# A change to a kernel

A Trainium2 kernel in raw Bass. Each change is traced through the code before it is run; then its result is given, and at the end why.

## The inputs

The reference program's inputs, by name, type and shape:

~~~text
x: float32 [1250, 512]
src: int32 [41250]
dst: int32 [41250]
L0_gnn_W1_l: float32 [512, 512]
L0_gnn_b1: float32 [512]
L0_gnn_W1_r: float32 [512, 512]
L0_gnn_W2_l: float32 [512, 512]
L0_gnn_b2: float32 [512]
L0_gnn_W2_r: float32 [512, 512]
L0_ffn_router_w1: float32 [128, 512]
L0_ffn_router_b1: float32 [128]
L0_ffn_router_w2: float32 [8, 128]
L0_ffn_router_b2: float32 [8]
L0_ffn_norm_s_w: float32 [512]
L0_ffn_norm_s_b: float32 [512]
L0_ffn_norm_t_w: float32 [512]
L0_ffn_norm_t_b: float32 [512]
L0_ffn_sp_in_w: float32 [4, 1536, 512]
L0_ffn_sp_in_b: float32 [4, 1536]
L0_ffn_sp_out_w: float32 [4, 512, 512]
L0_ffn_sp_out_b: float32 [4, 512]
L0_ffn_tq_w: float32 [4, 512, 512]
L0_ffn_tq_b: float32 [4, 512]
L0_ffn_tk_w: float32 [4, 512, 512]
L0_ffn_tk_b: float32 [4, 512]
L0_ffn_tv_w: float32 [4, 512, 512]
L0_ffn_tv_b: float32 [4, 512]
L0_ffn_tp_w: float32 [4, 512, 512]
L0_ffn_tp_b: float32 [4, 512]
L0_ffn_cross_in_w: float32 [1536, 512]
L0_ffn_cross_in_b: float32 [1536]
L0_ffn_cross_out_w: float32 [512, 512]
L0_ffn_cross_out_b: float32 [512]
L0_ffn_norm_mlp_w: float32 [512]
L0_ffn_norm_mlp_b: float32 [512]
L0_ffn_mlp_w1: float32 [2048, 512]
L0_ffn_mlp_b1: float32 [2048]
L0_ffn_mlp_w2: float32 [512, 2048]
L0_ffn_mlp_b2: float32 [512]
~~~

## The kernel

This version passes the check below. Parts that the changes do not touch are left out, as marked.

~~~python
from collections import namedtuple
from contextlib import ExitStack
import concourse.bass as bass
from concourse import mybir
F32 = mybir.dt.float32
F32R = mybir.dt.float32r
BF16 = mybir.dt.bfloat16
I32 = mybir.dt.int32
ALU = mybir.AluOpType
ACT = mybir.ActivationFunctionType
AX = mybir.AxisListType
ds = bass.ds
T, D, H, HD, NEXP = 1250, 512, 8, 64, 4
P = 125
NT = T // P
KC = D // 128
E = 41250
EC = E // P
EQ, EJ = 110, 3
EG = 4
NG = -(-EC // EG)
EP = EG * NG
WD = 20
WK = WD * NT
TA = T + WD
# ... lines 26 to 28 left out
BANK = 512
# ... lines 30 to 32 left out
DCH = [(0, 418), (418, 416), (834, 416)]
NPC = len(DCH) * KC
# ... lines 35 to 51 left out
def Sems(make, prefix, names):
    names = names.split()
    return namedtuple(prefix, names)(*[make(f"{prefix}_{n}") for n in names])
class Chain:
    def __init__(self, eng, sem, base=0):
        self.eng, self.sem, self.base, self.n = eng, sem, base, 0
    def __call__(self, ins):
        self.n += 1
        ins.then_inc(self.sem, 1)
        self.eng.wait_ge(self.sem, self.base + self.n)
class Attn:
    def __init__(self, turn, causal):
        self.turn, self.causal = turn, causal
        self.S = NT // 2 if causal else NT
# ... lines 66 to 72 left out
        self.cum = [sum(len(r) for r in self.runs[:k]) for k in range(self.S + 1)]
# ... lines 74 to 83 left out
    def parts(self, n):
# ... lines 85 to 88 left out
        at = P * (big + 1)
        at += at % 2
        if at < 2 * BANK < at + P * (small + 1) and P * (small + 1) <= BANK:
            at = 2 * BANK
        return [(big, 0, big + 1, 0), (small, at, small + 1, big + 1)]
    def runs_of(self, k):
        found = []
        for bank, (j0, count) in enumerate(self.spans):
            for part, (_, _, blocks, first) in enumerate(self.parts(k)):
                lo, hi = max(j0, first), min(j0 + count, first + blocks)
                if lo < hi:
                    found.append((bank, part, lo, hi))
# ... lines 101 to 105 left out
    def run(self, n, bank):
        upto = sum(1 for r in self.runs[n % self.S] if r[0] <= bank)
# ... lines 108 to 121 left out
    def chunks(self, m):
        found = []
        for at, (pair, offset, count) in enumerate(self.pairs_of(m)):
            for c in range(count):
                s = 1 if self.causal and c == count - 1 else 0
                found.append((c, offset + 252 * c + 126 * s, 252 * at + 126 * s, 252 - 126 * s, c == 0, c == count - 1))
# ... lines 128 to 152 left out
def gnn_ffn_program(nc, x, src, dst, weights, qkv_bias, out_bias, row_bias, ln_cols, mlp_b1,
                    router_w1, router_w2, router_b1, router_b2, out):
    with ExitStack() as ctx:
        def sb(name, shape, dt=F32):
            return ctx.enter_context(nc.sbuf_tensor(name, shape, dt))
        def sem(name):
            return ctx.enter_context(nc.semaphore(name))
        F = sb("F", [128, 22872])
# ... lines 161 to 185 left out
        ps = ctx.enter_context(nc.psum_tensor("ps", [128, 8, BANK], F32))
# ... lines 187 to 192 left out
        AT = F[:, 0:NT * TA].rearrange("p (h d) -> p h d", h=NT)
        RW = rows(F[:, 12700:17820])
        ZT = cols(F[:, 17872:22872])
        XA = rows(F[:, 0:5120])
        e_base = 12700
        def eview(off, n, parts=P):
            return F[0:parts, e_base + off:e_base + off + n]
# ... lines 200 to 212 left out
        lowest = tb[0:P, 764:764 + NG]
        first_d = tb[0:1, 848:848 + NG].bitcast(I32)
        key_b = tb[0:P, 932:932 + EP].bitcast(BF16).rearrange("p (g c u) -> p g c u", c=EG, u=2)
        lo_b = (tb[0:P, 1264:1264 + (EG - EA) * NG].bitcast(BF16)
                .rearrange("p (g c u) -> p g c u", c=EG - EA, u=2))
        top = tb[0:1, 1430:1432]
        highest, ten = eview(2546, NG, P), eview(2630, NG, P)
        spans, above = eview(2714, NG, 1), eview(2800, NG - 8, 1)
        z_base = 17872
        def zview(off, r, g, c):
            return (F[0:P, z_base + off:z_base + off + r * g * c // 2].bitcast(BF16)
                    .rearrange("p (r g c) -> p r g c", r=r, g=g))
        oh_key = zview(0, RING, EG, WK)
        oh_lo = zview(RING * EG * WK // 2, RING, EG, 128)
        sq_lo = zview(RING * EG * (WK + 128) // 2, 2, EA, 128)
        QK = F[:, 0:10000].rearrange("p (j m t) -> p j m t", j=2, m=KC)
        V = rows(F[:, 10000:15120])
        XR = cols(F[:, 10000:15000])
        PW = F[:, 15120:17872].rearrange("p (b t) -> p b t", b=2)
        PB = PW[:, :, 0:T]
        ACC = rows(F[:, 0:5120])
        XL = rows(F[:, 4880:10000])
        YL = V
        w1r = w_raw[:, 0, :]
        w2r = F[:, 17820:17828]
        y_sum = brow[0:P, :]
        RT = cols(F[:, 12700:17700])
# ... lines 240 to 245 stand in the diff
        rsum = TB[0:P, 2, 0:4 * NT].rearrange("p (a n) -> p a n", a=2)
        rinv = TB[0:P, 2, 4 * NT:6 * NT]
        ngm = TB[0:P, 2, 64:68]
        comb = [TB[0:HD, b, 0:504] for b in range(2)]
        X0 = (cols(R[:, 0:5000]), cols(R[:, 5000:10000]))
        X1 = (cols(R[:, 10000:15000]), cols(R[:, 15000:20000]))
        Y = (rows(R[:, 10000:15120]), rows(R[:, 15120:20240]))
        AS = [[R[0:P, 20240 + 1250 * p + 625 * h:20240 + 1250 * p + 625 * h + 625]
               .rearrange("p (c d) -> p c d", c=5) for h in range(2)] for p in range(2)]
        HB = 12096
        AC = [R[0:P, 20240 + 418 * i:20658 + 418 * i] for i in range(5)]
        QSH = [R[:, HB:HB + 1250], R[:, HB + 1250:HB + 2500]]
        QSL = [R[:, HB + 2500:HB + 3750], R[:, HB + 3750:HB + 5000]]
        KS = [R[:, HB + 5000:HB + 6250], R[:, HB + 6250:HB + 7500]]
        VS = [R[0:P, HB + 7500 + 1280 * b:HB + 8780 + 1280 * b].rearrange("p (c n) -> p c n", c=NT) for b in range(2)]
        KT = R[:, HB + 10060:HB + 10374]
        K_CUTS = [slice(lo, min(lo + 314, T)) for lo in range(0, T, 314)]
        ident_r = R[0:P, HB + 10374:HB + 10374 + P + 1]
        mask_r = R[0:P, HB + 10500:HB + 10500 + P + 2]
# ... lines 265 to 272 left out
        def probs(K, m, p, offset, width):
            at = (2 * p + m % 2) * K.W + offset
            return R[0:P, at:at + width]
        def probs_run(K, n, p, part, lo, hi):
            m, (i, _, _, first) = K.group_of(n), K.parts(n)[part]
            offset, count = [(o, c) for pair, o, c in K.pairs_of(m) if not K.causal or pair == i // 2][0]
            return (probs(K, m, p, offset, 252 * count).rearrange("p (c s t) -> p c s t", s=2, t=P + 1)
                    [:, lo - first:hi - first, i % 2, 0:P])
        deg_d = nc.dram_tensor("deg_d", [NT, P], F32, kind="Internal").ap()
        mm_d = nc.dram_tensor("mm_d", [2, EC], F32, kind="Internal").ap()
        x1_d = nc.dram_tensor("x1_d", [NT, P, D], F32, kind="Internal").ap()
        zt_d = nc.dram_tensor("zt_d", [128, KC, T], F32, kind="Internal").ap()
        xt_d = nc.dram_tensor("xt_d", [128, KC, T], F32, kind="Internal").ap()
        qc_d = nc.dram_tensor("qc_d", [128, KC, T], F32, kind="Internal").ap()
        def passes(eng):
            widest = eng.value_load(flags[0:1, 1:2], min_val=0, max_val=T - 1)
            return eng.snap((widest * 205) >> 12)
        const_ok, small_in, w_split, w_used = (sem(n) for n in ("const_ok", "small_in", "w_split", "w_used"))
        w_in = [sem("w_in0"), sem("w_in1")]
        ln_names = "var std nrm tr ev lk"
# ... lines 293 to 299 stand in the diff
        pj = {n: Sems(sem, "prod_" + n, names) for n, names in
              dict(g="ps a v", qk="a", v="ps v", u="a v t", uc="ps v", m1="a v t", m2="ps a v").items()}
        A = Sems(sem, "att", "qin0 qin1 cut scores negmax exp tr hi lo pv inv ihi ilo bc bot post norm lk")
        KS_, KT_, KC_ = Attn(0, False), Attn(1, True), Attn(2, False)
        KT_.after(KS_)
        KC_.after(KT_)
        ag = [Sems(sem, f"agg{n}", "hi lo pe cnt dv") for n in range(2)]
        e = Sems(sem, "edge", "in_ lk tr mm mmd mmi base flags ev")
        key_ready, lo_sq, lo_ready, oh_used, at_zero, at_added = (
            sem(n) for n in ("key_ready", "lo_sq", "lo_ready", "oh_used", "at_zero", "at_added"))
        far = Sems(sem, "far", "lk ready used added")
        at_done = sem("at_done")
        r = Sems(sem, "router", "in_ sums tr col h he l i lk")
        bcol_in = [sem(f"bcol_in{i}") for i in range(4)]
        ocol_in = [sem(f"ocol_in{i}") for i in range(2)]
        row_in, row_free, xr_in, qc_st, qc_in, zt_in, x1_st, fin, out_st, biasq, mask_ok, ysum, xa_in, x_sum, xl_in, zt_st, held = (
            sem(n) for n in ("row_in", "row_free", "xr_in", "qc_st", "qc_in", "zt_in", "x1_st", "fin", "out_st",
                             "biasq", "mask_ok", "ysum", "xa_in", "x_sum", "xl_in", "zt_st", "held"))
        unit_ok, acc_ok = sem("unit_ok"), sem("acc_ok")
        def inverse_part(K, part):
            i0, i1, views = spread_views(K)[part]
# ... lines 321 to 325 left out
        def _(eng):
            def load_units(unit, count, dram):
                for j in range(count):
# ... lines 329 to 341 left out
                        for half in range(2):
                            for j, t in ((0, QSL), (1, KS)):
                                eng.dma_start(t[b][64 * half:64 * half + 64, :].bitcast(F32),
                                              QK[64 * b:64 * b + 64, j, hp, :]
                                              ).then_inc((A.qin0, A.qin1)[b], 16)
            eng.dma_start(s_i, src.rearrange("(q r) -> q r", q=EQ)).then_inc(e.in_, 16)
            eng.dma_start(d_i, dst.rearrange("(q r) -> q r", q=EQ)).then_inc(e.in_, 16)
            for n, (lo, hi) in enumerate(X_LOADS):
                eng.dma_start(XA[0:P, lo:hi, :], x[lo:hi, :, :].rearrange("i p f -> p i f")).then_inc(x_in[n], 16)
            eng.dma_start(lncol[:], ln_cols[:, 0:6, :]).then_inc(small_in, 16)
            eng.dma_start(b1g, ln_cols[:, 6, :]).then_inc(small_in, 16)
            eng.dma_start(b1col[:], mlp_b1).then_inc(small_in, 16)
            eng.dma_start(rt[:, 0:1], router_b1).then_inc(small_in, 16)
            eng.dma_start(rt[0:1, 8:16], router_b2).then_inc(small_in, 16)
            eng.wait_ge(e.mm, 2)
            eng.dma_start(mm_d.rearrange("m (q j) -> q m j", j=EJ), mm2.rearrange("q (m j) -> q m j", m=2)
                          ).then_inc(e.mmd, 16)
            eng.wait_ge(e.mmd, 16)
            for m in range(2):
# ... lines 361 to 367 stand in the diff
                          allow_slow_non_contiguous=True).then_inc(deg.mem, 16)
            eng.wait_ge(deg.mem, 32)
            eng.wait_ge(sp["h"].lo, NPC)
            for i in range(NT):
                eng.dma_start(x_again[i], x[i, :, :]).then_inc(xa_in, 16)
            eng.wait_ge(w_split, 30)
            eng.dma_start(w1r, router_w1).then_inc(r.in_, 16)
            eng.dma_start(w2r, router_w2).then_inc(r.in_, 16)
            with eng.Fori(0, NT) as i:
                eng.wait_ge(ysum, i + 1)
                eng.dma_start(x1_d[ds(i, 1), :, :].rearrange("a p f -> p (a f)"),
                              RW[0:P, ds(i, 1), :].rearrange("p a f -> p (a f)")).then_inc(x1_st, 16)
            eng.wait_ge(x1_st, 16 * NT)
            eng.wait_ge(r.i, 2)
            e_s = eng.value_load(idx_i[0:1, 0:1], min_val=0, max_val=NEXP - 1)
            load_units(UNIT["qs"], 2, e_s * 16 + S0)
            e_t = eng.value_load(idx_i[0:1, 1:2], min_val=0, max_val=NEXP - 1)
            eng.dma_start(bcol[:], qkv_bias[ds(e_s, 1), :, :].rearrange("a p c -> p (a c)")).then_inc(bcol_in[0], 16)
            eng.dma_start(ocol[:], out_bias[ds(e_s, 1), :, :].rearrange("a p c -> p (a c)")).then_inc(ocol_in[0], 16)
# ... lines 387 to 441 left out
        def _(eng):
# ... lines 443 to 450 left out
            for t, step, count in ((iota_b, 1, WK), (rt[0:1, 16:20], -1, 4)):
                eng.iota(t, pattern=[[step, count]], base=4 if step < 0 else 0, channel_multiplier=0,
# ... lines 453 to 457 left out
            eng.memset(F[0:P, 5120:NT * TA], 0.0).then_inc(at_zero, 1)
            eng.memset(ones_sq, 1.0).then_inc(at_zero, 1)
            def hi_part(to, a):
                return eng.tensor_tensor(to, a, zero[0:to.shape[0], :].to_broadcast(list(to.shape)), ALU.add)
# ... lines 462 to 478 left out
            def spread(K, hp):
                q = K.pairs0 + hp
                eng.wait_ge(A.inv, q + 1)
                if hp:
                    eng.wait_ge(A.bc, 3 * q)
                for part in range(2):
                    hi, lo, value = inverse_part(K, part)
                    eng.tensor_tensor(hi, value, zero[0:P, :].unsqueeze(2).unsqueeze(3).to_broadcast(list(hi.shape)),
                                      ALU.add).then_inc(A.ihi, 1)
                    eng.wait_ge(A.ihi, 2 * q + part + 1)
                    eng.tensor_tensor(lo, value, hi.bitcast(F32), ALU.subtract).then_inc(A.ilo, 1)
            def unit_r():
                eng.wait_ge(x1_st, 16 * NT)
                hi_part(ident_r[:, 0:P], ident[0:P, 0:P]).then_inc(unit_ok, 1)
                eng.tensor_tensor(ident_r[:, P:P + 1], zero[0:P, :], zero[0:P, :], ALU.add).then_inc(unit_ok, 1)
# ... lines 494 to 500 left out
            def residual_rows():
# ... lines 502 to 504 left out
                for i in range(NT):
# ... lines 506 to 509 left out
                    eng.tensor_tensor(y, y, brow[0:P, :], ALU.add).then_inc(y_ready, 1)
# ... lines 511 to 514 left out
            def cut_heads(K):
                for hp in range(H // 2):
                    for b in range(2):
# ... lines 518 to 523 left out
                        for part, sl in enumerate(K_CUTS):
                            keys, top_ = KS[b][64:128, sl], KT[64:128, 0:sl.stop - sl.start]
                            eng.tensor_tensor(top_, keys.bitcast(F32), zero[64:128, :].to_broadcast(list(top_.shape)),
                                              ALU.add).then_inc(A.cut, 1)
                            eng.wait_ge(A.cut, n0 + 2 + 2 * part)
                            eng.tensor_tensor(keys, keys.bitcast(F32), top_.bitcast(F32), ALU.subtract
                                              ).then_inc(A.cut, 1)
                            eng.wait_ge(A.cut, n0 + 3 + 2 * part)
# ... lines 532 to 539 left out
                        eng.sem_inc(held, 1)
                        eng.wait_ge(pj["v"].v, NT * (K.turn + 1))
                        vh = V[0:P, :, 128 * hp + 64 * b:128 * hp + 64 * b + 64]
                        eng.tensor_copy(VS[b][:, :, 0:64], vh).then_inc(A.cut, 1)
                        eng.wait_ge(A.cut, n0 + 12)
                        eng.sem_inc(held, 1)
                        eng.tensor_tensor(VS[b][:, :, 64:128], vh, VS[b][:, :, 0:64].bitcast(F32), ALU.subtract
                                          ).then_inc(A.cut, 1)
                    if hp:
                        if hp == 1:
                            eng.wait_ge(w_used, UNIT[("us", "ut", "uc")[K.turn]])
                        spread(K, hp - 1)
                u = UNIT[("us", "ut", "uc")[K.turn]]
                cut_units(u, u + ahead(K))
                if K.turn == 2:
                    residual_rows()
                eng.wait_ge(A.bc, 3 * (K.pairs0 + H // 2))
            eng.wait_ge(const_ok, 12)
            cut_units(0, 4)
# ... lines 559 to 565 stand in the diff
                eng.wait_ge(pj["g"].v, G1N + NT + i + 1)
                eng.sem_inc(held, 1)
                rw = RW[0:P, i, :]
                eng.tensor_tensor(rw, rw, x_again[i], ALU.add).then_inc(x_sum, 1)
            cut_units(UNIT["qs"], UNIT["us"])
            unit_r()
            cut_heads(KS_)
            cut_units(UNIT["us"] + ahead(KS_), UNIT["ut"])
            cut_heads(KT_)
            cut_units(UNIT["ut"] + ahead(KT_), UNIT["uc"])
            cut_heads(KC_)
            cut_units(UNIT["uc"] + ahead(KC_), UNIT["mlp"])
            for i in range(NT):
                tk = slice(P * i, P * i + P)
                eng.wait_ge(ln3.ev, i + 3)
                eng.tensor_tensor(X0[0][:, :, tk], ZT[:, :, tk], zero[:, :].unsqueeze(2).to_broadcast([128, KC, P]),
                                  ALU.add).then_inc(sp["m"].hi, 1)
            with eng.Fori(0, 2 * NQ) as q:
                for s in range(4):
                    cut_unit(q * 4 + (UNIT["mlp"] + s), s)
        @block.tensor
        def _(eng):
# ... lines 588 to 599 left out
            def product_cols(J, unit, X, free, n0=0, k_ready=None, k0=0, last=None, rows=None, tiles=None):
                for m in range(4):
                    eng.wait_ge(w_split, 2 * (unit + m) + 2)
                    if not isinstance(n0, int) or n0 + m >= 2:
                        eng.wait_ge(free, n0 + m - 1)
# ... lines 605 to 608 left out
                    def part(k, lo, n):
                        wk = slice(128 * k, 128 * k + 128)
                        return three(flat(m % 2)[:, lo:lo + n], w_hi[:, m, wk], w_lo[:, m, wk],
                                     X[0][:, k, lo:lo + n], X[1][:, k, lo:lo + n], k == 0, k == KC - 1)
                    if m == 0 and k_ready is not None:
                        for k in range(KC):
                            eng.wait_ge(k_ready, k0 + k + 1)
                            for lo, n in CHUNKS:
                                ins = part(k, lo, n)
                    else:
                        for lo, n in CHUNKS:
                            if m == 0 and tiles is not None:
                                eng.wait_ge(tiles, -(-(lo + n) // P))
                            for k in range(KC):
                                ins = part(k, lo, n)
                    ins.then_inc(w_used, 1)
            def product_part(J, i, k, unit, X, free, n0=0, ready=None, k0=0):
                if k == 0 and (not isinstance(n0, int) or n0 + i >= 2):
                    eng.wait_ge(free, n0 + i - 1)
# ... lines 628 to 632 left out
                ins = three(ps[0:P, 6 + i % 2, :], X[0][:, k, tk], X[1][:, k, tk],
# ... lines 634 to 641 left out
            def product_tile(J, i, unit, X, free, n0=0, ready=None, k0=0):
                for k in range(KC):
                    product_part(J, i, k, unit, X, free, n0, ready, k0)
            def product_rows(J, unit, X, free, n0=0, ready=None, k0=0, again=False, evicted=None,
                             chunks=None, held_at=()):
                for lo, hi in BLOCKS:
                    for k in range(KC):
                        if k == 0 and chunks is not None:
                            eng.wait_ge(chunks, KC * sum(1 for at, n in DCH if at < P * hi))
# ... lines 651 to 654 left out
                        for i in range(lo, hi):
                            tk = slice(P * i, P * i + P)
                            if k == 0 and i >= 8:
                                eng.wait_ge(free, n0 + i - 7)
                            elif k == 0 and again:
                                eng.wait_ge(free, n0 - NT + (i + 9 if i < 2 else i + 1))
                            if k == 0 and i in (2, 5) and evicted is not None:
                                eng.wait_ge(evicted[0], evicted[1] - (1 if i == 2 else 0))
                            for tile, came, count in held_at:
                                if k == 0 and i == tile:
                                    eng.wait_ge(came, count)
                            ins = three(ps[0:P, bank_of(i), :], X[0][:, k, tk], X[1][:, k, tk],
# ... lines 667 to 673 left out
            def piece(n, k):
                m, (lo, count) = n // len(DCH), DCH[n % len(DCH)]
                if k == 0:
                    eng.wait_ge(w_split, 2 * (UNIT["g1r"] + m) + 2)
                    eng.wait_ge(pj["g"].v, NT + n - 1)
                wk = slice(128 * k, 128 * k + 128)
                ins = three(ps[:, pair_bank(n), 0:count], w_hi[:, m, wk], w_lo[:, m, wk],
                            X0[0][:, k, lo:lo + count], X0[1][:, k, lo:lo + count], k == 0, k == KC - 1)
                if k == KC - 1:
                    ins.then_inc(pj["g"].ps, 1)
                    if n % len(DCH) == len(DCH) - 1:
                        eng.wait_ge(pj["g"].ps, NT + n + 1)
                        eng.sem_inc(w_used, 1)
            def gather_cols(nlo):
                A = ag[0]
                for c, (lo, n) in enumerate(DCH):
                    for k in range(NT):
                        s = NT * c + k
                        eng.wait_ge(A.hi, s + 1)
                        to = [ps[:, (4 * c + m) % 8, 0:n] for m in range(KC)]
# ... lines 694 to 700 stand in the diff
                            for m in range(KC):
                                eng.matmul(to[m], Y[0][0:P, k, feats[m]], AC[4][:, 0:n], start=False, stop=False)
                        for m in range(KC):
# ... lines 704 to 714 stand in the diff
                eng.wait_ge(key_ready, g + 1)
                if g >= 4:
                    eng.wait_ge(at_added, g - 3)
                for c in range(EG):
                    ins = eng.matmul(ps[:, g % 4, 0:WK], oh_lo[:, g % RING, c, :], oh_key[:, g % RING, c, :],
                                     start=(c == 0), stop=(c == EG - 1))
                ins.then_inc(oh_used, 1)
            def far_groups(extra):
                done = eng.alloc_register("far_done")
                eng.reg_mov(done, 0)
                with eng.If(extra > 0):
                    with eng.Fori(0, extra):
                        with eng.Fori(0, NG):
                            now = eng.snap(done)
                            eng.wait_ge(far.ready, now + 1)
                            for c in range(EG):
                                ins = eng.matmul(ps[:, 0, 0:WK], oh_lo[:, 0, c, :], oh_key[:, 0, c, :],
                                                 start=(c == 0), stop=(c == EG - 1))
                            ins.then_inc(far.used, 1)
                            eng.reg_add(done, done, 1)
            def aggregate(nlo):
                L, A = ln2, ag[1]
                def sums(i, b):
                    eng.wait_ge(A.dv, i + 1)
# ... lines 739 to 758 left out
            def scores(K, n):
# ... lines 760 to 762 left out
                free = -1
                b = h % 2
                for i, first, blocks, _ in K.parts(n):
# ... lines 766 to 769 left out
                    at = first
                    while at < end:
                        bank = at // BANK
                        to = min(end, BANK * bank + BANK)
                        if bank > free:
                            free = bank
                            if n >= 2:
                                eng.wait_ge(A.lo, K.run(n - 2, bank))
                        keys = KS[b][:, at - first:to - first]
                        piece = flat(n % 2)[0:P, at:to]
# ... lines 780 to 782 left out
                        if diagonal:
                            d = max(at, d0)
# ... lines 785 to 787 left out
                        at = to
                ins.then_inc(A.scores, 1)
            def turn_probs(K, n):
                eng.wait_ge(A.exp, K.super(n))
                for bank, (j0, count) in enumerate(K.spans):
                    for j in range(j0, j0 + count):
# ... lines 794 to 825 left out
            def attend(K):
# ... lines 827 to 830 left out
                for n in range(K.N + 2):
# ... lines 832 to 841 left out
                    elif h and k == 1:
                        values(K, 3 * h - 1, 0, 6)
                    elif k in (2, 3) and n < K.N:
                        values(K, 3 * h, 6 * (k - 2), 6 * (k - 2) + 6)
                    elif k == 4:
# ... lines 847 to 864 left out
            for g in range(NG):
# ... lines 866 to 870 left out
                done = [(g + d - KC * NT) * KC * NPC // (NG - 1 - KC * NT) for d in range(2)]
# ... lines 872 to 877 left out
            product_rows(pj["g"], UNIT["g2l"], X0, pj["g"].v, n0=G1N, chunks=sp["h"].lo,
                         held_at=[(i, ag[0].dv, NPC - 3 + i - 2) for i in range(2, 6)])
# ... lines 880 to 935 left out
        def _(eng):
# ... lines 937 to 944 left out
            def cut_hi(S, get, X, affine):
                for k in range(KC):
                    if affine:
                        eng.wait_ge(S.val, k + 1)
                    eng.activation(X[0][:, k, :], get(k), ACT.Copy).then_inc(S.hi, 1)
# ... lines 950 to 954 left out
            def attend(K):
                def exponentials(n):
# ... lines 957 to 960 left out
                    for part, (i, at, blocks, first) in enumerate(K.parts(n)):
                        u = NT * (h % 2) + i
                        ins = eng.activation(PW[0:P, n % 2, P * first:P * first + P * blocks],
                                             flat(n % 2)[0:P, at:at + P * blocks], ACT.Exp,
                                             bias=ngm[0:P, 2 * (n % 2) + part:2 * (n % 2) + part + 1],
                                             accum_out=rsum[:, h // 2 % 2, u:u + 1])
                    ins.then_inc(A.exp, 1)
                def probs_hi(n):
# ... lines 969 to 971 left out
                    for bank, part, lo, hi in K.runs[n % K.S]:
                        j0 = K.spans[bank][0]
                        eng.wait_ge(A.tr, K.bank(n, bank))
                        eng.activation(probs_run(K, n, 0, part, lo, hi),
# ... lines 976 to 984 left out
                for n in range(K.N + 2):
# ... lines 986 to 991 left out
                    if n == K.ends:
                        q = K.pairs0 + H // 2 - 1
                        eng.wait_ge(A.inv, q + 1)
                        eng.wait_ge(A.bc, 3 * q)
                        for part in range(2):
                            hi, _, value = inverse_part(K, part)
# ... lines 998 to 1009 left out
            def rows_hi(J, n0, first_i=0, end_i=NT, at=bank_of):
                for i in range(first_i, end_i):
                    eng.wait_ge(J.ps, n0 + i + 1)
                    eng.activation(Y[0][0:P, i, :], ps[0:P, at(i), :], ACT.Copy).then_inc(J.a, 1)
            def aggregate():
                A, L = ag[1], ln2
                def half(i, h):
                    if i < NT:
                        eng.wait_ge(A.pe, 2 * i + h + 1)
                        eng.activation(AS[0][h], AT[0:P, 5 * h:5 * h + 5, P * i:P * i + P], ACT.Copy).then_inc(A.hi, 1)
# ... lines 1020 to 1051 left out
            for g in range(NG):
                if g + 1 < NG:
# ... lines 1054 to 1058 left out
            eng.wait_ge(at_added, NG)
            eng.wait_ge(at_done, 1)
            G = ag[0]
            def rectified(q):
                (lo, n), m = DCH[q // KC], q % KC
                eng.wait_ge(G.cnt, q + 1)
                eng.activation(X0[0][:, m, lo:lo + n], total[q % 3][:, 0:n], ACT.Relu).then_inc(sp["h"].hi, 1)
            for c, (lo, n) in enumerate(DCH):
                for k in range(NT):
# ... lines 1068 to 1070 left out
                    eng.activation(AC[s % 4][:, 0:n], AT[0:P, k, lo:lo + n], ACT.Copy).then_inc(G.hi, 1)
# ... lines 1072 to 1087 left out
            def cut_out(S, K, X=X1):
                eng.wait_ge(A.norm, 3 * (K.pairs0 + H // 2))
                cut_hi(S, lambda k: ZT[:, k, :], X, False)
            def out_hi(J, n0, X=X0):
                for m in range(4):
                    eng.wait_ge(J.v, n0 + m + 1)
                    eng.activation(X[0][:, m, :], PB[:, m % 2, :], ACT.Copy).then_inc(J.a, 1)
# ... lines 1095 to 1138 left out
        def _(eng):
            for s, n in ((ln0.tr, 2), (ln0.ev, 2), (ln2.tr, 2), (ln2.ev, 2), (ln3.tr, 2),
                         (ln3.ev, 2), (ag[1].pe, 2), (ag[1].dv, 2)):
                eng.sem_inc(s, n)
            link = Chain(eng, e.lk)
            eng.wait_ge(e.in_, 32)
            eng.tensor_copy(s_f, s_i).then_inc(e.lk, 1)
            eng.tensor_copy(d_f, d_i).then_inc(e.lk, 1)
            link.n = 2
            eng.wait_ge(e.lk, 2)
            link(eng.tensor_scalar(h_f, s_f, float(P), None, ALU.is_ge))
            for j in range(2, NT):
                link(eng.scalar_tensor_tensor(out=h_f, in0=s_f, scalar=float(P * j), in1=h_f, op0=ALU.is_ge, op1=ALU.add))
            link(eng.scalar_tensor_tensor(out=l_f, in0=h_f, scalar=float(P), in1=s_f, op0=ALU.mult, op1=ALU.subtract))
            eng.scalar_tensor_tensor(out=k_f, in0=d_f, scalar=float(NT), in1=h_f, op0=ALU.mult, op1=ALU.add
                                     ).then_inc(e.mm, 1)
            d3 = d_f.rearrange("q (j p) -> q j p", j=EJ)
            link(eng.tensor_reduce(out=mm2[:, 0:3], in_=d3, op=ALU.min, axis=AX.X))
            eng.tensor_reduce(out=mm2[:, 3:6], in_=d3, op=ALU.max, axis=AX.X).then_inc(e.mm, 1)
# ... lines 1158 to 1162 left out
            c = Chain(eng, ln0.lk)
            for i in range(NT + 1):
# ... lines 1165 to 1169 left out
                if i:
                    b = (i - 1) % 2
                    eng.wait_ge(ln0.std, i)
                    c(eng.reciprocal(sd[0:P, b, 1:2], sd[0:P, b, 0:1]))
# ... lines 1174 to 1179 left out
            link(eng.tensor_reduce(out=lowest, in_=four[:, 0, :, :], op=ALU.min, axis=AX.X))
            link(eng.tensor_reduce(out=highest, in_=four[:, 1, :, :], op=ALU.max, axis=AX.X))
            link(eng.tensor_scalar(ten, lowest, float(NT), None, ALU.mult))
            key4 = keyT.rearrange("p (g c) -> p g c", c=EG)
            link(eng.tensor_tensor(key4, key4, ten.unsqueeze(2).to_broadcast([P, NG, EG]), ALU.subtract))
# ... lines 1185 to 1190 left out
            link(eng.tensor_reduce(out=top[:, 1:2], in_=spans, op=ALU.max, axis=AX.X))
            link(eng.tensor_tensor(above, highest[0:1, 0:NG - 8], lowest[0:1, 8:NG], ALU.is_ge))
            link(eng.tensor_reduce(out=top[:, 0:1], in_=above, op=ALU.max, axis=AX.X))
            eng.tensor_scalar(flags[:, 0:1], top[:, 0:1], 1.0, None, ALU.mult).then_inc(e.flags, 1)
            eng.tensor_scalar(flags[:, 1:2], top[:, 1:2], 1.0, None, ALU.mult).then_inc(e.flags, 1)
            def cut_lo(S, get, X):
                for k in range(KC):
                    eng.wait_ge(S.hi, k + 1)
                    eng.tensor_tensor(X[1][:, k, :], get(k), X[0][:, k, :].bitcast(F32), ALU.subtract).then_inc(S.lo, 1)
            def cut_affine(S, w, b, X, stored=False):
                for k in range(KC):
# ... lines 1202 to 1205 left out
                    eng.tensor_scalar(PB[:, k % 2, :], ZT[:, k, :], lncol[:, w, k:k + 1], lncol[:, b, k:k + 1],
                                      ALU.mult, ALU.add).then_inc(S.val, 1)
                    if k:
                        lo_affine(S, X, k - 1)
                lo_affine(S, X, KC - 1)
            def lo_affine(S, X, k):
                eng.wait_ge(S.hi, k + 1)
                eng.tensor_tensor(X[1][:, k, :], PB[:, k % 2, :], X[0][:, k, :].bitcast(F32), ALU.subtract
# ... lines 1214 to 1216 left out
            def rows_lo(J, a0, first_i=0, end_i=NT, at=bank_of):
                for i in range(first_i, end_i):
                    eng.wait_ge(J.a, a0 + i + 1)
                    eng.tensor_tensor(Y[1][0:P, i, :], ps[0:P, at(i), :], Y[0][0:P, i, :].bitcast(F32), ALU.subtract
                                      ).then_inc(J.v, 1)
            def row_bias(J, dst_, n0, i, at=bank_of):
                eng.wait_ge(J.ps, n0 + i + 1)
                eng.tensor_tensor(dst_[0:P, i, :], ps[0:P, at(i), :], brow[0:P, :], ALU.add).then_inc(J.v, 1)
# ... lines 1225 to 1230 left out
            def aggregate(nlo):
                A, L = ag[1], ln2
                def stage_lo(i):
                    with eng.If(nlo > 0):
                        for h in range(2):
                            eng.wait_ge(A.hi, 2 * i + h + 1)
                            eng.tensor_tensor(AS[1][h], AT[0:P, 5 * h:5 * h + 5, ds(i * P, P)], AS[0][h].bitcast(F32),
                                              ALU.subtract).then_inc(A.lo, 1)
                def residual(i):
# ... lines 1240 to 1242 left out
                    eng.scalar_tensor_tensor(out=rw, in0=ps[0:P, b, :], scalar=rcnt[0:P, i, :], in1=rw,
                                             op0=ALU.mult, op1=ALU.add).then_inc(A.dv, 1)
                    eng.wait_ge(A.dv, i + 3)
                    c(eng.bn_stats(stats[0:P, b, :], rw))
                    eng.bn_aggr(mr1[0:P, i, :], stats[0:P, b, :]).then_inc(L.var, 1)
                def first_norm(i):
# ... lines 1249 to 1252 left out
                    c(eng.reciprocal(mr1[0:P, i, 1:2], sd[0:P, b, 0:1]))
# ... lines 1254 to 1257 left out
                    if i:
                        if i >= 2:
                            eng.wait_ge(r.sums, i - 1)
                        eng.tensor_tensor(y_sum, TB[0:P, 0, :] if i == 1 else y_sum, y, ALU.add).then_inc(r.sums, 1)
                def second_norm(i):
                    b = i % 2
                    eng.wait_ge(L.std, 2 * i + 2)
                    c(eng.reciprocal(mv[0:P, b, 1:2], sd[0:P, b, 1:2]))
# ... lines 1266 to 1268 left out
                c = Chain(eng, L.lk)
# ... lines 1270 to 1279 left out
            def one_hots(g):
                if g >= RING:
                    eng.wait_ge(oh_used, g - RING + 1)
                def pairs(iota, n, count):
                    return iota.rearrange("p (c u) -> p c u", u=2).unsqueeze(1).to_broadcast([P, count, n // 2, 2])
# ... lines 1285 to 1291 left out
            def add_group(g):
                d0 = eng.value_load(first_d[0:1, g:g + 1], min_val=0, max_val=T - 1)
                eng.wait_ge(oh_used, g + 1)
                if g:
                    eng.wait_ge(at_added, g)
                to = AT[0:P, :, ds(d0, WD)]
                eng.tensor_tensor(to, ps[0:P, g % 4, 0:WK].rearrange("p (d h) -> p h d", h=NT), to, ALU.add
                                  ).then_inc(at_added, 1)
            def far_groups(extra):
# ... lines 1301 to 1303 left out
                with eng.If(extra > 0):
                    with eng.Fori(0, extra):
                        n = eng.snap(links)
                        eng.tensor_scalar(keyT, keyT, float(WK), None, ALU.subtract).then_inc(far.lk, 1)
                        eng.wait_ge(far.lk, n + 1)
                        eng.tensor_scalar(lowest, lowest, float(WD), float(T), ALU.add, ALU.min).then_inc(far.lk, 1)
                        eng.wait_ge(far.lk, n + 2)
                        eng.tensor_scalar(first_d, lowest[0:1, :], 1.0, None, ALU.mult).then_inc(far.lk, 1)
                        eng.wait_ge(far.lk, n + 3)
                        eng.reg_add(links, links, 3)
                        with eng.Fori(0, NG) as g:
                            now = eng.snap(done)
                            d0 = eng.value_load(first_d[0:1, ds(g, 1)], min_val=0, max_val=T)
                            for c in range(EG):
                                eng.tensor_scalar(oh_lo[:, 0, c, :], iota_b[:, 0:128], loT[:, ds(g * EG + c, 1)], 0.0,
                                                  ALU.add, ALU.is_equal)
# ... lines 1320 to 1323 left out
                            to = AT[0:P, :, ds(d0, WD)]
                            eng.tensor_tensor(to, ps[0:P, 0, 0:WK].rearrange("p (d h) -> p h d", h=NT), to, ALU.add
# ... lines 1326 to 1332 left out
            def ends(n):
                return KC * NT + -(-(KC * n + KC) * (NG - 1 - KC * NT) // (KC * NPC)) - 1
            def plus_bias(n):
                m, (lo, count) = n // len(DCH), DCH[n % len(DCH)]
# ... lines 1337 to 1339 left out
                eng.tensor_scalar(RT[:, m, lo:lo + count], ps[:, pair_bank(n), 0:count], b1g[:, m:m + 1], None,
                                  ALU.add).then_inc(pj["g"].v, 1)
            pieces = 0
            for g in range(NG + LAG):
                if g < NG:
# ... lines 1345 to 1348 left out
                if g % KC == 2 and 0 <= i < NT:
                    rows_lo(pj["g"], 0, i, i + 1, pair_bank)
                while pieces < NPC and ends(pieces) < g - 1:
                    plus_bias(pieces)
                    pieces += 1
            while pieces < NPC:
                plus_bias(pieces)
                pieces += 1
            eng.wait_ge(pj["g"].v, G1N)
            eng.wait_ge(at_added, NG)
            eng.wait_ge(e.flags, 2)
            nlo = eng.value_load(flags[0:1, 0:1], min_val=0, max_val=1)
            far_groups(passes(eng))
            G = ag[0]
            def remainder(s):
                (lo, n), k = DCH[s // NT], s % NT
                with eng.If(nlo > 0):
                    eng.wait_ge(G.hi, s + 1)
                    if s:
# ... lines 1368 to 1389 stand in the diff
            def plus_own(q):
                (lo, n), m = DCH[q // KC], q % KC
                eng.wait_ge(G.dv, q + 1)
                if q >= 3:
                    eng.wait_ge(sp["h"].lo, q - 2)
                eng.tensor_tensor(total[q % 3][:, 0:n], scaled[q % 2][:, 0:n], RT[:, m, lo:lo + n], ALU.add
                                  ).then_inc(G.cnt, 1)
            def rectified_lo(q):
                (lo, n), m = DCH[q // KC], q % KC
                eng.wait_ge(sp["h"].hi, q + 1)
                eng.scalar_tensor_tensor(out=X0[1][:, m, lo:lo + n], in0=total[q % 3][:, 0:n], scalar=0.0,
                                         in1=X0[0][:, m, lo:lo + n].bitcast(F32), op0=ALU.max, op1=ALU.subtract
                                         ).then_inc(sp["h"].lo, 1)
            def means(c):
                for q in range(KC * c, KC * c + KC + 2):
                    if q < KC * c + KC:
                        mean(q)
                    if KC * c < q <= KC * c + KC:
                        plus_own(q - 1)
                    if q >= KC * c + 2:
                        if c < len(DCH) - 1:
                            remainder(NT * c + NT + q - KC * c - 1)
# ... lines 1412 to 1426 stand in the diff
            eng.wait_ge(deg.mem, 32)
            aggregate(nlo)
            eng.wait_ge(r.l, 1)
            link = Chain(eng, r.lk)
            link(eng.tensor_tensor(rt[0:1, 24:32], ps[0:1, 5, 16:24], rt[0:1, 8:16], ALU.add))
            for j in range(2):
                lg = rt[0:1, 24 + 4 * j:28 + 4 * j]
                link(eng.tensor_reduce(out=rt[0:1, 32:33], in_=lg, op=ALU.max, axis=AX.X))
                link(eng.scalar_tensor_tensor(out=rt[0:1, 36:40], in0=lg, scalar=rt[0:1, 32:33], in1=rt[0:1, 16:20],
                                              op0=ALU.is_equal, op1=ALU.mult))
                link(eng.tensor_reduce(out=rt[0:1, 33:34], in_=rt[0:1, 36:40], op=ALU.max, axis=AX.X))
                eng.tensor_scalar(idx_i[0:1, j:j + 1], rt[0:1, 33:34], -1.0, 4.0, ALU.mult, ALU.add).then_inc(r.i, 1)
            def scaled_bias(n, came):
                eng.wait_ge(came, 16)
                eng.tensor_scalar(bcol_q[:], bcol[:, 0:4], SCALE, None, ALU.mult).then_inc(biasq, 1)
            def attend(K):
                def greatest(n):
                    eng.wait_ge(A.scores, K.super(n))
                    for part, (_, at, blocks, _) in enumerate(K.parts(n)):
                        ins = eng.tensor_reduce(out=ngm[0:P, 2 * (n % 2) + part:2 * (n % 2) + part + 1],
                                                in_=flat(n % 2)[0:P, at:at + P * blocks], op=ALU.max, axis=AX.X,
                                                negate=True)
                    ins.then_inc(A.negmax, 1)
                def probs_lo(n):
                    for bank, part, lo, hi in K.runs[n % K.S]:
                        j0 = K.spans[bank][0]
                        eng.wait_ge(A.hi, K.run(n, bank))
                        eng.tensor_tensor(probs_run(K, n, 1, part, lo, hi),
                                          ps[0:P, 3 * (n % 2) + bank, P * (lo - j0):P * (hi - j0)]
                                          .rearrange("p (c t) -> p c t", c=hi - lo),
                                          probs_run(K, n, 0, part, lo, hi).bitcast(F32), ALU.subtract).then_inc(A.lo, 1)
                def output(m):
# ... lines 1459 to 1463 left out
                    for at, (pair, _, _) in enumerate(K.pairs_of(m)):
                        o = (ZT[64 * b:64 * b + 64, h // 2, 2 * P * pair:2 * P * pair + 2 * P]
                             .rearrange("p (s t) -> p s t", s=2))
                        halves = [a.rearrange("p (s t) -> p s t", s=2)[:, :, 0:P]
                                  for a in (ps[0:HD, pair_bank(m), 252 * at:252 * at + 252],
                                            comb[m % 2][:, 252 * at:252 * at + 252])]
                        ins = eng.tensor_tensor(o, halves[0], halves[1], ALU.add)
                    ins.then_inc(A.post, 1)
                def inverses(pair):
# ... lines 1473 to 1476 left out
                    eng.reciprocal(rinv, rsum[:, pair % 2, :]).then_inc(A.inv, 1)
                def inverses_lo(pair):
                    for part in range(2):
                        eng.wait_ge(A.ihi, 2 * (K.pairs0 + pair) + part + 1)
                        hi, lo, value = inverse_part(K, part)
# ... lines 1482 to 1507 left out
            def out_val(J, unit, n0, residual=False, X=X0):
                for m in range(4):
                    eng.wait_ge(w_used, unit + m + 1)
                    if residual:
                        ins = eng.scalar_tensor_tensor(out=PB[:, m % 2, :], in0=flat(m % 2)[:, 0:T],
                                                       scalar=ocol[:, m:m + 1], in1=XR[:, m, :], op0=ALU.add, op1=ALU.add)
                    else:
                        ins = eng.tensor_scalar(PB[:, m % 2, :], flat(m % 2)[:, 0:T], ocol[:, m:m + 1], None, ALU.add)
                    ins.then_inc(J.v, 1)
                    eng.wait_ge(J.a, n0 + m + 1)
                    eng.tensor_tensor(X[1][:, m, :], PB[:, m % 2, :], X[0][:, m, :].bitcast(F32), ALU.subtract
# ... lines 1519 to 1525 left out
            link = Chain(eng, A.lk)
# ... lines 1527 to 1529 left out
            out_val(pj["u"], UNIT["us"], 0, X=X1)
# ... lines 1531 to 1545 left out
            c = Chain(eng, ln3.lk)
            def attended(i):
# ... lines 1548 to 1550 left out
                eng.tensor_tensor(y, ps[0:P, 6 + i % 2, :], y, ALU.add).then_inc(J.v, 1)
                eng.wait_ge(J.v, i + 1)
                stat(ln3, i % 2, y, c)
            def normed(i):
                b = i % 2
                eng.wait_ge(ln3.std, i + 1)
                c(eng.reciprocal(sd[0:P, b, 1:2], sd[0:P, b, 0:1]))
# ... lines 1558 to 1572 left out
            for i in range(NT):
                if i == NT - 1:
                    eng.wait_ge(acc_ok, 1)
                eng.tensor_tensor(ACC[0:P, i, :], YL[0:P, i, :], XL[0:P, i, :], ALU.add).then_inc(acc_ok, 1)
            eng.wait_ge(acc_ok, NT)
            eng.wait_ge(row_in, 16 * 6)
            for i in range(NT):
                eng.tensor_tensor(ACC[0:P, i, :], ACC[0:P, i, :], brow[0:P, :], ALU.add).then_inc(pj["m2"].a, 1)
            eng.wait_ge(pj["m2"].a, NT)
            def mlp(q):
# ... lines 1583 to 1591 left out
                for i in range(NT):
                    eng.wait_ge(J2.ps, NT * q + i + 1)
                    ins = eng.tensor_tensor(ACC[0:P, i, :], ps[0:P, bank_of(i), :], ACC[0:P, i, :], ALU.add)
# ... lines 1595 to 1608 left out
            for i in range(NT):
                eng.wait_ge(J2.ps, NT * q + i + 1)
                eng.tensor_tensor(ACC[0:P, i, :], ps[0:P, bank_of(i), :], ACC[0:P, i, :], ALU.add).then_inc(fin, 1)
                eng.wait_ge(fin, i + 1)
                eng.sem_inc(J2.v, 1)
def kernel(**inputs):
# ... lines 1615 to 1641 left out
    data = {
# ... lines 1643 to 1649 left out
        "ln_cols": np.stack([by_cols(f[n]) for n in ("norm_s_w", "norm_s_b", "norm_t_w", "norm_t_b",
                                                     "norm_mlp_w", "norm_mlp_b")]
                            + [by_cols(a["L0_gnn_b1"])], axis=1),
# ... lines 1653 to 1668 left out
~~~

## The check

Each version is built for the chip and then run in the instruction-level simulator with its race detector on. The run must end, and the outputs must be finite and agree with the reference within bounds. A version can fail by a data race, a semaphore race, a deadlock, NaN or inf, wrong values, a read of memory that it has not written, or a refusal by the build. The simulator fills memory that was never written with NaN and refuses most reads of bytes that still belong to an earlier tile. The race detector takes semaphore waits and drains, with what follows from them, as order. Queue order serves between TensorE's matmuls and transposes, except in the row-tile case below; on another engine it does not order a compute instruction's write after an earlier compute instruction's read, whatever the distance. It also counts as data races, when nothing orders them, two engines on one PSUM bank and 32-partition quadrant, reads included; two matmuls from different row tiles of one tiling mode into one bank and quadrant; and two Pool instructions in which different Q7 cores both read or both write the same 16 partitions, the cores being counted from each operand's start partition. A wait on an engine's compute instruction covers its earlier compute instructions. Most reads of SBUF or PSUM bytes last written under another tensor's name are refused, padding included.

## Change 1, to the kernel above

~~~diff
--- before.py
+++ after.py
@@ -240,6 +240,7 @@
         ones_sq = F[0:P, 17700:17828]
         SA = F[0:P, 17872:19122]
         RB = F[:, 19122:20372]
+        part_sums = F[0:P, 20372:22462]
         scaled = [F[:, 20372 + 418 * i:20790 + 418 * i] for i in range(2)]
         total = [F[:, 21208 + 418 * i:21626 + 418 * i] for i in range(3)]
         x_again = [F[0:P, 17872 + 512 * i:18384 + 512 * i] for i in range(NT - 1)] + [TB[0:P, 0, :]]
@@ -293,7 +294,7 @@
         ln0, ln2, ln3 = (Sems(sem, n, ln_names) for n in ("lnx", "lnz", "lnm"))
         y_norm, y_ready = sem("y_norm"), sem("y_ready")
         x_in = [sem(f"x_in{i}") for i in range(3)]
-        deg = Sems(sem, "deg", "sum ps inv mem")
+        deg = Sems(sem, "deg", "lk sum ps free inv mem")
         sp = {n: Sems(sem, "cut_" + n, names) for n, names in
               dict(x="hi lo", h="hi lo", s="val hi lo", os="hi lo", t="val hi lo st0 st1", ot="hi lo", oc="hi lo",
                    m="hi lo").items()}
@@ -361,7 +362,7 @@
                 eng.dma_start(dbc[:, m, 0:EC], mm_d[m:m + 1, :].to_broadcast([P, EC])).then_inc(e.mmi, 16)
             load_row(0, ROWB["g2"])
             load_units(0, 16, G0)
-            eng.wait_ge(deg.inv, 6)
+            eng.wait_ge(deg.inv, 3)
             eng.dma_start(deg_d.rearrange("i p -> (i p)").unsqueeze(0), RB[0:1, :]).then_inc(deg.mem, 16)
             eng.wait_ge(deg.mem, 16)
             eng.dma_start(rcnt[0:P, :, 0], deg_d.rearrange("i p -> p i"),
@@ -559,7 +560,7 @@
             eng.wait_ge(ln0.tr, NT + 2)
             eng.memset(F[0:P, 0:5120], 0.0).then_inc(at_zero, 1)
             cut_units(4, 8)
-            eng.wait_ge(at_added, NG)
+            eng.wait_ge(deg.sum, 3)
             cut_units(8, UNIT["qs"])
             eng.wait_ge(xa_in, 16 * NT)
             for i in range(NT):
@@ -694,7 +695,11 @@
                         feats = [slice(128 * m, 128 * m + 128) for m in range(KC)]
                         for m in range(KC):
                             if k == 0 and c:
-                                eng.wait_ge(*((deg.inv, (3, 3, 5, 1)[m]) if c == 1 else (A.dv, m + 1)))
+                                if c == 2:
+                                    eng.wait_ge(A.dv, m + 1)
+                                    eng.wait_ge(deg.free, 3)
+                                elif m >= 2:
+                                    eng.wait_ge(deg.free, 4 - m)
                             eng.matmul(to[m], Y[0][0:P, k, feats[m]], AC[s % 4][:, 0:n], start=(k == 0), stop=False)
                         with eng.If(nlo > 0):
                             eng.wait_ge(A.lo, s + 1)
@@ -704,11 +709,13 @@
                             ins = eng.matmul(to[m], Y[1][0:P, k, feats[m]], AC[s % 4][:, 0:n], start=False,
                                              stop=(k == NT - 1))
                         ins.then_inc(A.pe, 1)
-                        if c == 0 and k in (3, 6, 9):
-                            d = k // 3 - 1
+                        if (c, k) in ((0, 4), (0, 7), (1, 7)):
+                            d = ((0, 4), (0, 7), (1, 7)).index((c, k))
                             at, count = DCH[d]
                             eng.wait_ge(deg.sum, d + 1)
-                            eng.matmul(ps[:, (7, 4, 6)[d], 0:count], ones_sq, SA[:, at:at + count],
+                            if d == 2:
+                                eng.wait_ge(A.dv, 1)
+                            eng.matmul(ps[:, (7, 6, 0)[d], 0:count], ones_sq, SA[:, at:at + count],
                                        start=True, stop=True).then_inc(deg.ps, 1)
             def group(g):
                 eng.wait_ge(lo_ready, g + 1)
@@ -1368,22 +1375,27 @@
                         eng.wait_ge(G.pe, s)
                     eng.tensor_tensor(AC[4][:, 0:n], AT[0:P, k, lo:lo + n], AC[s % 4][:, 0:n].bitcast(F32), ALU.subtract
                                       ).then_inc(G.lo, 1)
+            sum_link = Chain(eng, deg.lk)
             def degrees(d):
                 lo, n = DCH[d]
-                eng.tensor_reduce(out=SA[:, lo:lo + n], in_=AT[0:P, :, lo:lo + n].rearrange("p h d -> p d h"),
-                                  op=ALU.add, axis=AX.X).then_inc(deg.sum, 1)
+                part = part_sums[:, 0:5 * n].rearrange("p (h d) -> p h d", h=5)
+                sum_link(eng.tensor_tensor(part, AT[0:P, 0:5, lo:lo + n], AT[0:P, 5:10, lo:lo + n], ALU.add))
+                sum_link(eng.tensor_tensor(part[:, 0:2, :], part[:, 0:2, :], part[:, 2:4, :], ALU.add))
+                sum_link(eng.tensor_tensor(part[:, 0, :], part[:, 0, :], part[:, 1, :], ALU.add))
+                eng.tensor_tensor(SA[:, lo:lo + n], part[:, 0, :], part[:, 4, :], ALU.add).then_inc(deg.sum, 1)
+            def at_least_one(d):
+                lo, n = DCH[d]
+                eng.wait_ge(deg.ps, d + 1)
+                eng.tensor_scalar(RB[:, lo:lo + n], ps[:, (7, 6, 0)[d], 0:n], 1.0, None, ALU.max).then_inc(deg.free, 1)
             def inverse_degrees(d):
                 lo, n = DCH[d]
-                rb = RB[:, lo:lo + n]
-                eng.wait_ge(deg.ps, d + 1)
-                eng.tensor_scalar(rb, ps[:, (7, 4, 6)[d], 0:n], 1.0, None, ALU.max).then_inc(deg.inv, 1)
-                eng.wait_ge(deg.inv, 2 * d + 1)
-                eng.reciprocal(rb, rb).then_inc(deg.inv, 1)
+                eng.wait_ge(deg.free, d + 1)
+                eng.reciprocal(RB[:, lo:lo + n], RB[:, lo:lo + n]).then_inc(deg.inv, 1)
             def mean(q):
                 (lo, n), m = DCH[q // KC], q % KC
                 if m == 0:
                     eng.wait_ge(G.pe, NT * (q // KC) + NT)
-                    eng.wait_ge(deg.inv, 2 * (q // KC) + 2)
+                    eng.wait_ge(deg.inv, q // KC + 1)
                 if q >= 2:
                     eng.wait_ge(G.cnt, q - 1)
                 eng.tensor_tensor(scaled[q % 2][:, 0:n], ps[:, q % 8, 0:n], RB[:, lo:lo + n], ALU.mult).then_inc(G.dv, 1)
@@ -1412,15 +1424,24 @@
                         rectified_lo(q - 2)
             for s in range(NT):
                 remainder(s)
-                if s in (0, 2, 5):
-                    degrees((0, 2, 5).index(s))
-                if s in (4, 7, 9):
-                    inverse_degrees((4, 7, 9).index(s))
+                if s in (0, 3):
+                    degrees(s // 3)
+                if s == 5:
+                    at_least_one(0)
+                    inverse_degrees(0)
+                if s == 8:
+                    at_least_one(1)
+            degrees(2)
             for c in range(1, len(DCH)):
                 remainder(NT * c)
                 means(c - 1)
                 for k in range(KC + 1, NT):
                     remainder(NT * c + k)
+                    if c == 1 and k == 8:
+                        inverse_degrees(1)
+                        at_least_one(2)
+                if c == 1:
+                    inverse_degrees(2)
             means(len(DCH) - 1)
             rows_lo(pj["g"], NT)
             rows_bias(pj["g"], RW, G1N + NT, 1)
~~~

### Trace

1. The diff in order:
 - New `part_sums = F[0:P, 20372:22462]`, 2090 columns, over `scaled` (20372:21208) and `total` (21208:22462).
 - `deg` gains semaphores `lk` and `free`.
 - The loader waits `deg.inv` 3, not 6.
 - Pool waits `deg.sum` 3, not `at_added` NG, before `cut_units(8, ...)`.
 - `gather_cols` has new waits before each bank's first matmul at c = 1 and 2.
 - The degree matmuls move to (0,4), (0,7), (1,7) and banks 7, 6, 0.
 - `degrees` becomes four adds through `part_sums`; `at_least_one` is split from `inverse_degrees`; `mean` waits `deg.inv` q//KC + 1.
 - The DVE calling order changes.

2. Extents. The largest `n` is 418, and 5*418 = 2090 fits the view and stays below F's 22872. The operands are F32 SBUF at start partition 0 on VectorE, which is legal. The view is written by the first add before any read. `x_again` reuses 17872:22480 only after `sp["h"].lo` reaches NPC = 12, well after the sums. No new memory is taken.

3. Are the earlier bytes of 20372:22462 free at `degrees(0)`? Of those bytes, 20372:20752 lie in the one-hot area from 17872; the rest were last read through `ZT`, in the cuts into `X0` that come before the one-hots. DVE waits `at_added` NG first, and each `add_group` waits `oh_used`, so the matmuls reading one-hots are complete. This closes.

4. Arithmetic for `degrees(0)`, n = 418: add 1 makes part h = head h + head h+5, for 5 planes. Add 2 makes planes 0,1 += planes 2,3. Add 3 makes plane 0 += plane 1. Add 4 writes `SA` = plane 0 + plane 4. All ten heads are counted once. `sum_link` waits after adds 1, 2 and 3 (`deg.lk` 1, 2, 3), so each read sees a finished write.

5. The fourth add only does `.then_inc(deg.sum, 1)`, with no wait. Which line orders its reads of planes 0 and 4 before the next write of `part_sums`? The next write is add 1 of `degrees(1)` at s = 3. Between them on DVE stand `remainder(1)`, `remainder(2)` and `remainder(3)`. Their waits `G.hi` and `G.pe` are inside `with eng.If(nlo > 0)`.

6. Case nlo = 0: the three remainders run no wait. PE's first `eng.wait_ge(deg.sum, 1)` is at (0,4), and DVE takes nothing back from it before s = 3. `at_least_one(0)`, which waits `deg.ps` 1, comes only at s = 5. The last DVE wait before add 1 of `degrees(1)` is therefore `deg.lk` 3, which covers add 3, not add 4. Add 1 of `degrees(1)` writes 5*416 columns from 20372, over plane 0 (20372:20790) and most of plane 4 (22044:22462), which add 4 reads. Queue order on VectorE does not order that write after the read under the check. The chain's wait for 4 comes after the write.

7. Case nlo = 1: `remainder(2)` waits `G.pe` 2. PE waited `A.lo` 2, incremented by `remainder(1)`, which follows add 4 of `degrees(0)`. That path orders the pair. So what is nlo in an ordinary run? `flags[0]` is the maximum of `highest[0:NG-8] >= lowest[8:NG]`: whether a group's greatest destination reaches the least of the group eight later. A group is EG*P = 500 edges and there are 33 edges per node. With sorted destinations, which the 20-wide windows suggest, only a node with thousands of edges sets it. nlo = 0 is the ordinary value; the input itself is not printed.

8. The same question for the end of the phase: `degrees(2)` runs after s = 9, then `remainder(10)` (empty for nlo = 0), then `mean(0)`. It waits `G.pe` 10 and `deg.inv` 1. `deg.inv` 1 comes from `inverse_degrees(0)`, before `degrees(2)`. PE by `G.pe` 10 has waited only `deg.sum` 1 and 2. `mean(0)` writes `scaled[0]`, 20372:20790, which is plane 0 read by the last add of `degrees(2)`. Here too no wait covers the read. `plus_own(0)` waits `G.dv` 1, so the `total` part is ordered.

9. Between `degrees(1)` and `degrees(2)`: `at_least_one(1)` waits `deg.ps` 2, produced after PE waited `deg.sum` 2. That closes this pair.

10. PSUM. Chunk 0 uses banks 0-3, so degree products in 7 and 6 do not touch it. The degree products now use banks 7, 6 and 0, none of them bank 4 or 5, so m = 0, 1 of c = 1 need none of the removed `deg.inv` waits. Bank 6 waits `deg.free` 2 and bank 7 waits `deg.free` 1 before c = 1 writes them. Bank 0 at (1,7) waits `A.dv` 1, after `mean(0)` read it, and c = 2 waits `deg.free` 3. These are ordered.

11. Progress. At (1,7) PE needs `deg.sum` 3 and `A.dv` 1; DVE gives both from `G.pe` 10. `at_least_one(2)` runs after `remainder(18)`, which needs at most `G.pe` 18, and then `deg.ps` 3, which PE posts after s = 17. `deg.free` 3 follows, then `deg.inv` 3. `mean(4)` waits `deg.inv` 2, given at k = 8; `mean(8)` needs 3. No cycle appears.

12. `RB`: each reciprocal waits `deg.free` d + 1 after the maximum. The loader's `deg.inv` 3 is the full count of three. Pool's `deg.sum` 3 is later than `at_added` NG on DVE, so it is stronger.

13. Weighing: data, banks and counts come out right, and no hang is seen. Two reuses of `part_sums` on DVE, at `degrees(1)` and `mean(0)`, follow unawaited reads when nlo = 0. The first does not depend on timing in that case. The forecast is a data race report, met first at add 1 of `degrees(1)` against add 4 of `degrees(0)`.

Verdict before the run: it fails with a data race (chance of passing: 9 in 100).

### Result

The version failed with a data race.

~~~text
RaceCondition: Single-core race (core 0)
WRITE(F) without proper synchronization with prior op READ(F) which is DVE instruction #349, but this WRITE is only synchronized with DVE instructions through #348.
Prior Instruction I-19267 : DVE TensorTensor wait:S[deg_lk]>=3 out=[dt.float32@F_set+17872:[[22872, 125], [1, 418]]] in=[dt.float32@F_set+20372:[[22872, 125], [1, 418]], dt.float32@F_set+22044:[[22872, 125], [1, 418]]] op=AluOpType.add  update:S[deg_sum]++1
Current Instruction I-19288 : DVE TensorTensor out=[dt.float32@F_set+20372:[[22872, 125], [1, 2080]]] in=[dt.float32@F_set+418:[[22872, 125], [1270, 5], [1, 416]], dt.float32@F_set+6768:[[22872, 125], [1270, 5], [1, 416]]] op=AluOpType.add  update:S[deg_lk]++1
~~~

## Trying a fix

Steps 5 and 6 found this: prior I-19267 (DVE #349) is add 4 of `degrees(0)`, and current I-19288 is add 1 of `degrees(1)`, ordered only through #348. Add 4 needs its own wait inside `degrees`; placed there, it also closes the `mean(0)` reuse of step 8.

~~~diff
--- before.py
+++ after.py
@@ -1384,4 +1384,5 @@
                 sum_link(eng.tensor_tensor(part[:, 0, :], part[:, 0, :], part[:, 1, :], ALU.add))
                 eng.tensor_tensor(SA[:, lo:lo + n], part[:, 0, :], part[:, 4, :], ALU.add).then_inc(deg.sum, 1)
+                eng.wait_ge(deg.sum, d + 1)
             def at_least_one(d):
                 lo, n = DCH[d]
~~~

`degrees` runs for d = 0, 1, 2, and only its fourth add raises `deg.sum`, so the counts 1, 2 and 3 match. Each wait follows its own increment and cannot deadlock. It orders the reads of `part_sums` before `degrees(1)`, `degrees(2)` and `mean(0)`. The `deg.free` and `deg.inv` increments are ordered by the printed waits. The remaining risk is a second fault that the first hid, perhaps in left-out lines around the moved Pool wait. Chance of passing: 90 in 100.

The patched version passed the check.

The patched version passed the simulator check and was not run on a chip. `eng.wait_ge(deg.sum, d + 1)` cures the fault: it waits on the reading add's own increment. After `degrees(1)` the scratch does not need it, since `at_least_one(1)` already orders `degrees(2)`. Its effect on `mean(0)` was not tested alone. The forecast allowed for left-out lines; the pass showed no second fault there.

## Why change 1 failed

The deciding rule is the check's: queue order on DVE does not order a write after an earlier read, whatever the distance. Waits under `with eng.If(nlo > 0)` give no order when that branch is skipped.

Before the change, `tensor_reduce` wrote `SA` straight from `AT`, with no shared scratch to reuse.

Harm on a chip is unclear: the Trainium skill measures a stale read after a write on this engine, while the pair here is a write after a read.

The trace in hindsight. The forecast was right. Step 6 decided it, naming the pair, the count 3 and the unawaited fourth add. Step 1 misstates one item: at c = 1 the diff puts waits only before m = 2 and 3 (banks 6 and 7), none before m = 0 and 1, as step 10 says; the verdict does not rest on it. Step 7 rested on a guess that the destinations are sorted, since the input is not printed; the reported race fits nlo = 0, because the `nlo > 0` path would order the pair. Step 8's second race, `mean(0)` against the last add of `degrees(2)`, was not run as a failure. The patched version orders that pair too, with the same added line at d = 2. Its pass also agrees with steps 10 and 11, that banks and progress hold. Step 9 was sound.

To carry over. When a VectorE scratch is reused, check that waits order its last read before the next write of the same bytes, also through other views. The order may come from a wait on the reader itself, on a later compute instruction of its engine, or through another engine. On the path that skips a runtime `If`, do not count the waits inside it.
